# A change to a kernel

A Trainium2 kernel in raw Bass. Each change is traced through the code before it is run; then its result is given, and at the end why.

## The inputs

From the reference program:

~~~python
kernel_name = 'mk_recurrent_d1_jaxref_r8_69c168'
~~~

The reference program's inputs, by name, type and shape:

~~~text
L0_attn_x: float32 [8, 256, 128]
L0_attn_Wq: float32 [128, 128]
L0_attn_Wk: float32 [128, 128]
L0_attn_Wv: float32 [128, 128]
L0_attn_Wp: float32 [128, 128]
L0_attn_bp: float32 [128]
L0_attn_conv_w: float32 [128, 3]
L0_attn_conv_b: float32 [128]
L0_ffn_Wqkv: float32 [6, 128, 3072]
L0_ffn_q_scale: float32 [6, 64]
L0_ffn_k_scale: float32 [6, 64]
L0_ffn_Wo: float32 [6, 1024, 128]
L0_ffn_ln_g: float32 [6, 128]
L0_ffn_ln_b: float32 [6, 128]
L0_ffn_W1: float32 [6, 128, 682]
L0_ffn_b1: float32 [6, 682]
L0_ffn_W2: float32 [6, 341, 128]
L0_ffn_b2: float32 [6, 128]
~~~

## The kernel

This version passes the check below. Parts that the changes do not touch are left out, as marked.

~~~python
from contextlib import ExitStack
import numpy as np
import concourse.bass as bass
from concourse import mybir
F32 = mybir.dt.float32
F32R = mybir.dt.float32r
BF16 = mybir.dt.bfloat16
ALU = mybir.AluOpType
ACT = mybir.ActivationFunctionType
AX = mybir.AxisListType.X
P = 128
BATCHES, TOKENS, DIM = 8, 256, 128
DEPTH, HEADS, HEAD, WINDOW = 6, 16, 64, 32
INNER = HEADS * HEAD
FF = DIM * 4 * 2 // 3
QK_SCALE = 8.0
ALL = BATCHES * TOKENS
TILES = TOKENS // P
OCTET = 8 * HEAD
PAIRS = OCTET // P
CHUNKS = INNER // P
UNITS = 4
STEPS = DEPTH * BATCHES
LAG = 3
SLICES = 8
SLICE = 3 * INNER // SLICES
FF_ROWS = [min(P, FF - P * i) for i in range((FF + P - 1) // P)]
FF_N = len(FF_ROWS)
MASKED = -1.0e30
SHIFTED = TOKENS + 1
PADDED = TOKENS + 2
NORMS = 16 + TILES
SQ_SCALE = 2.0 ** 16
LN_EPS = 1e-5
LINEAR_HEAD = DIM // HEADS
TWO = 2 * TOKENS
TWOS = BATCHES // 2
TWO_TILES = TWO // P
STATE = DIM + HEADS
def build(nc, x, wq, wk, wv, wp, bp, conv_w, conv_b, wqkv, q_scale, k_scale, wo, ln_g, ln_b, w1, b1, w2,
          rotary, masks, eye, head_block, out):
    with ExitStack() as ctx:
        def sb(name, shape, dt=F32):
            return ctx.enter_context(nc.sbuf_tensor(name, shape, dt))
        def bank(name):
            return ctx.enter_context(nc.psum_tensor(name, [P, 512], F32))
        def sem(name):
            return ctx.enter_context(nc.semaphore(name))
# ... lines 49 to 102 left out
        mask_f = qk[:, 0].rearrange("p a b -> p (a b)")
        squared = squares[:].rearrange("p a b -> p (a b)")
        q_feat, k_feat = qk_rot[:, 0], qk_rot[:, 1]
        q_exp, k_exp = q_t[:, 0], q_t[:, 1]
# ... lines 107 to 114 left out
        w1_early = [staged[l % 2][:, 2 * FF * (l // 2):2 * FF * (l // 2 + 1)] for l in range(DEPTH)]
        ps_q, ps_k, ps_v, ps_qs, ps_tk, ps_po, ps_a, ps_f = (
            bank(n) for n in ("ps_q", "ps_k", "ps_v", "ps_qs", "ps_tk", "ps_po", "ps_a", "ps_f"))
        x_loaded = [sem(f"x_loaded_{p}") for p in range(TWOS)]
        eye_loaded, linear_loaded, table_loaded, mask_loaded = (
# ... lines 120 to 136 left out
        x_ready, xs_rounded, xs_ready = sem("x_ready"), sem("xs_rounded"), sem("xs_ready")
        q_done, k_done, v_done = sem("q_done"), sem("k_done"), sem("v_done")
        tq_done, tk_done, pt_done, s_done, o_done = sem("tq_done"), sem("tk_done"), sem("pt_done"), sem("s_done"), sem("o_done")
        wo_half_done, wo_done, mean_done, var_done, ff1_done, ff2_done = sem("wo_half_done"), sem("wo_done"), sem("mean_done"), sem("var_done"), sem("ff1_done"), sem("ff2_done")
        rstd_done = sem("rstd_done")
        q_squared, k_squared, v_copied, q_turned, k_turned, p_turned, exp_done, attn_copied = (
            sem(n) for n in ("q_squared", "k_squared", "v_copied", "q_turned", "k_turned", "p_turned", "exp_done", "attn_copied"))
        ssq_logged, rn_started, ln_squared, ff1_copied, gelu_done, silu_exp = (
            sem(n) for n in ("ssq_logged", "rn_started", "ln_squared", "ff1_copied", "gelu_done", "silu_exp"))
        q_scaled, k_scaled, ssq_done, ssq_clamped, rn_step, rnorm_done = (
            sem(n) for n in ("q_scaled", "k_scaled", "ssq_done", "ssq_clamped", "rn_step", "rnorm_done"))
        max_done, sub_done, sum_done, inv_done = sem("max_done"), sem("sub_done"), sem("sum_done"), sem("inv_done")
        mid_done, centered, var_ready, xn_ready, ff_mixed, final, final_step = (
            sem(n) for n in ("mid_done", "centered", "var_ready", "xn_ready", "ff_mixed", "final", "final_step"))
        q_added, k_added, q_normed, k_normed, p_normed = (
            sem(n) for n in ("q_added", "k_added", "q_normed", "k_normed", "p_normed"))
        def live(u):
            return not isinstance(u, int) or 0 <= u < UNITS * STEPS
        def live_batch(m):
            return not isinstance(m, int) or 0 <= m < STEPS
        def normed(n, j):
            return live(UNITS * n + j) or (j == 1 and live_batch(n - 2))
        def norms_before(n, j):
            u = UNITS * n + j
            return u if live(u) else UNITS * STEPS + n - STEPS
        def wait(eng, s, value):
            if not isinstance(value, int) or value > 0:
                eng.wait_ge(s, value)
        def columns(m):
            if isinstance(m, int):
                return slice(m % BATCHES * TOKENS, m % BATCHES * TOKENS + TOKENS)
            return bass.ds(m % BATCHES * TOKENS, TOKENS)
        def two(p):
            return slice(TWO * p, TWO * p + TWO)
        def by_tile(t):
            return t.rearrange("p (t c) -> p t c", c=P)
        def batch_of(m):
            return m % BATCHES if isinstance(m, int) else bass.ds(m % BATCHES, 1)
        def state(m, rows=slice(0, P), cols=slice(0, SHIFTED)):
            if isinstance(m, int):
                return x_run[rows, m % BATCHES, cols]
            return x_run[rows, bass.ds(m % BATCHES, 1), cols].rearrange("p a b -> p (a b)")
        def middle(m, cols=slice(0, SHIFTED)):
            if isinstance(m, int):
                return x_mid[:, m % 2, cols]
            return x_mid[:, bass.ds(m % 2, 1), cols].rearrange("p a b -> p (a b)")
        def span(start, size):
            return slice(start, start + size) if isinstance(start, int) else bass.ds(start, size)
        def iterations(eng, body, last_layer_differs=False):
            for n in range(LAG):
                body(n)
            if last_layer_differs:
                with eng.Fori(LAG, (DEPTH - 1) * BATCHES) as n:
                    body(n)
                with eng.Fori((DEPTH - 1) * BATCHES, STEPS - 1) as n:
                    body(n, True)
                body(STEPS - 1)
            else:
                with eng.Fori(LAG, STEPS) as n:
                    body(n)
            for n in range(STEPS, STEPS + LAG):
                body(n)
        silu_e = squares[:].rearrange("p a b -> p (a b)")
        def silu_at(n, j):
            if not isinstance(n, int) or n < STEPS:
                return []
            slot = UNITS * (n - STEPS) + j
            if 1 <= slot < BATCHES:
                return [slot - 1]
            return [BATCHES - 1] if slot == UNITS * (LAG - 1) + 2 else []
        block = ctx.enter_context(nc.Block())
        @block.sync
        def _(sp):
# ... lines 210 to 224 left out
            def layer_of(t, l):
                return t[l] if isinstance(l, int) else t[bass.ds(l, 1)].rearrange("a p c -> (a p) c")
            def load_wo(l, h):
                wait(sp, (wo_half_done, wo_done)[h], BATCHES * l)
                cols = slice(h * CHUNKS // 2 * DIM, (h + 1) * CHUNKS // 2 * DIM)
                sp.dma_start(wo_sb[:].rearrange("p c d -> p (c d)")[:, cols],
                             (wo[l] if isinstance(l, int) else layer_of(wo, l))[:, cols]).then_inc(wo_loaded[h], 16)
            def load_w1(l):
                wait(sp, ff1_done, FF_N * BATCHES * l)
                sp.dma_start(w1_sb[:], layer_of(w1, l)).then_inc(w1_loaded, 16)
            def load_w2(l):
                wait(sp, ff2_done, BATCHES * l)
                sp.dma_start(w2_sb[:].rearrange("p c d -> p (c d)"), layer_of(w2, l)).then_inc(w2_loaded, 16)
            def shift_v(n, j):
                wait(sp, v_copied, UNITS * n + j + 1)
                sp.dma_start(v_back[WINDOW:P, j, :], v_own[0:P - WINDOW, j, :]).then_inc(v_shifted[j], 16)
                if j % 2:
                    sp.dma_start(v_back[0:WINDOW, j, :], v_own[P - WINDOW:P, j - 1, :]).then_inc(v_shifted[j], 16)
# ... lines 243 to 255 left out
            def body(n, b=3, l=0, slices=True):
                if slices:
                    load_slice(n + SLICES)
                for j in range(UNITS):
                    shift_v(n, j)
                    if b == 0 and j >= 2:
                        load_wo(l, j - 2)
                    if b == 2 and j == 0:
                        load_w1(l)
                    if b == 2 and j == 2:
                        load_w2(l)
# ... lines 267 to 287 left out
        def _(pool):
# ... lines 289 to 306 left out
            def passed():
                nc.gpsimd.sem_inc(pool_passed, 1)
            def split_slice(k):
                raw = w_raw[:, span(k % 2 * SLICE, SLICE)]
                to = span(k % (2 * SLICES) * SLICE, SLICE)
                pool.wait_ge(raw_loaded, k * 16 + 16)
                passed()
                nc.gpsimd.tensor_copy(w_hi[:, to], raw).then_inc(w_rounded, 1)
                pool.wait_ge(w_rounded, k + 1)
                passed()
                nc.gpsimd.tensor_tensor(w_lo[:, to], raw, w_hi[:, to].bitcast(F32), ALU.subtract).then_inc(w_split, 1)
            for k in range(SLICES):
                split_slice(k)
            def heads(t):
                return t.rearrange("p (h d) -> p h d", d=HEAD)
            def add_halves(u, s):
                for i, scaled, added in ((0, q_scaled, q_added), (1, k_scaled, k_added)):
                    pool.wait_ge(scaled, u + 1)
                    nc.gpsimd.tensor_tensor(qk[:, s, i, :], qk[:, s, i, :], qk_rot[:, s, i, :],
                                            ALU.add).then_inc(added, 1)
            def normalise(u, s):
                pool.wait_ge(rnorm_done, u + 1)
                for i, added, normed in ((0, q_added, q_normed), (1, k_added, k_normed)):
                    pool.wait_ge(added, u + 1)
                    nc.gpsimd.tensor_tensor(heads(qk[:, s, i, :]), heads(qk[:, s, i, :]),
                                            rnorm[:, s, 8 * i:8 * i + 8].unsqueeze(2).to_broadcast([P, 8, HEAD]),
                                            ALU.mult).then_inc(normed, 1)
            def divide(u, s):
                pool.wait_ge(inv_done, u + 1)
                nc.gpsimd.tensor_tensor(heads(prob[:, s, :]), heads(prob[:, s, :]),
                                        row_inv[:, s, :].unsqueeze(2).to_broadcast([P, 8, HEAD]),
                                        ALU.mult).then_inc(p_normed, 1)
            def ff_gate(m):
                pool.wait_ge(gelu_done, m + 1)
                wait(pool, ff2_done, m)
                nc.gpsimd.tensor_tensor(ff_m[:, 0:FF_N - 1, 1:SHIFTED], ff_a[:, 0:FF_N - 1, :], ff_g[:, 0:FF_N - 1, :], ALU.mult)
                rows = slice(0, FF_ROWS[-1])
                nc.gpsimd.tensor_tensor(ff_m[rows, FF_N - 1, 1:SHIFTED], ff_a[rows, FF_N - 1, :], ff_g[rows, FF_N - 1, :],
                                        ALU.mult).then_inc(ff_mixed, 1)
            def round_x(n):
                pool.wait_ge(x_ready, n + 1)
                wait(pool, v_done, UNITS * n)
                passed()
                nc.gpsimd.tensor_copy(xs_hi[:], state(n, cols=slice(0, TOKENS))).then_inc(xs_rounded, 1)
# ... lines 351 to 354 left out
            def clear_edges():
                pool.wait_ge(bias_done, 1)
                nc.gpsimd.memset(v_back[0:WINDOW, 0:UNITS:2, :], 0.0)
                nc.gpsimd.memset(attn_t[:, :, 0:PADDED:SHIFTED], 0.0)
            def body(n, last_layer=False):
                split = n < (DEPTH - 1) * BATCHES if isinstance(n, int) else not last_layer
                for j in range(UNITS):
                    u = UNITS * n + j
                    if live(u - 3):
                        divide(u - 3, (j - 3) % 2)
                    if live(u):
                        add_halves(u, j % 2)
                    if isinstance(n, int) and u == 0:
                        clear_edges()
                    if j == 1 and live_batch(n - 3):
                        ff_gate(n - 3)
                    if j == 2 and split:
                        wait(pool, v_done, UNITS * n)
                        split_slice(n + SLICES)
                    if j == 3 and live(UNITS * (n + 1)):
                        round_x(n + 1)
                    if live(u):
                        normalise(u, j % 2)
            round_x(0)
            iterations(pool, body, last_layer_differs=True)
        @block.tensor
        def _(pe):
            def mm(o, lhs, rhs, start, stop, **kw):
                return nc.tensor.matmul(o, lhs, rhs, start=start, stop=stop, **kw)
            pe.wait_ge(memset_done, 1)
            norm_bank = (ps_qs, ps_tk, ps_po, ps_a)
            def pre_mean_of(p):
                pe.wait_ge(x_loaded[p], 16)
                mm(norm_bank[p][:], mean_w[:], x_in[:, two(p)], True, True).then_inc(pre_mean, 1)
            def pre_var_of(p):
                pe.wait_ge(pre_squared, p + 1)
                for t in range(TWO_TILES):
                    at = TWO_TILES * p + t
                    last = mm(ps_f[:, at:at + 1], squared[:, P * at:P * at + P], mean_w[:, 0:1], True, True)
                last.then_inc(pre_var, 1)
            def pre_spread_of(p):
                if p == 0:
                    pe.wait_ge(eye_loaded, 16)
                    pe.wait_ge(pre_rstd, 1)
                for t in range(TWO_TILES):
                    at = TWO_TILES * p + t
                    last = mm(norm_bank[p][:, P * t:P * t + P], rnorm[:, 0, at:at + 1].to_broadcast([P, P]), ident[:], True, True)
                last.then_inc(pre_spread, 1)
# ... lines 403 to 411 left out
            def linear_q(p):
                if p == 0:
                    pe.wait_ge(linear_loaded, 16 * 8)
                pe.wait_ge(pre_normed, p + 1)
                wait(pe, lin_q_feat, p)
                mm(ps_q[:], wqt, s_out[:, two(p)], True, True).then_inc(lin_q, 1)
            def linear_kv(p, ps, w, kept, done):
                wait(pe, kept, p)
                for t in range(TWO_TILES):
                    at = TWO * p + P * t
                    last = mm(ps[:, P * t:P * t + P], s_out[:, at:at + P], w, True, True)
                last.then_inc(done, 1)
            def linear_read(p):
                pe.wait_ge(lin_masked, p + 1)
# ... lines 426 to 433 left out
            def linear_turn(p):
                pe.wait_ge(lin_divided, p + 1)
                wait(pe, lin_mixed, p)
                for t in range(TWO_TILES):
                    last = nc.tensor.transpose(ps_tk[:, P * t:P * t + P], read[:, P * t:P * t + P], ident[:])
                last.then_inc(lin_turned, 1)
            def linear_project(p):
                if p == 0:
                    pe.wait_ge(pre_normed, TWOS - 1)
                pe.wait_ge(lin_mixed, p + 1)
                wait(pe, lin_stored, p)
                mm(ps_po[:], wpt, mixed, True, True).then_inc(lin_out, 1)
            for p in range(TWOS):
                pre_mean_of(p)
            for p in range(TWOS):
                pre_var_of(p)
            for p in range(TWOS):
                pre_spread_of(p)
            for p in range(TWOS + 1):
                if p > 0:
                    linear_state(p - 1)
                if p < TWOS:
                    linear_q(p)
                    linear_kv(p, ps_k, wkt, lin_k_feat, lin_k)
                if p > 0:
                    linear_read(p - 1)
                if p < TWOS:
                    linear_kv(p, ps_v, wvt, lin_v_kept, lin_v)
                if p > 0:
                    linear_turn(p - 1)
                    linear_project(p - 1)
            pe.wait_ge(consts_ready, 1)
            def turn_qk(u, i, s):
                ps, normed, read, done = ((ps_qs, q_normed, sub_done, tq_done), (ps_tk, k_normed, k_turned, tk_done))[i]
                wait(pe, read, u)
                pe.wait_ge(normed, u + 1)
                for c in range(PAIRS):
                    last = nc.tensor.transpose(ps[:, P * c:P * c + P], qk[:, s, i, P * c:P * c + P], ident[:])
                last.then_inc(done, 1)
            def turn_p(u, s):
                wait(pe, attn_copied, u)
                pe.wait_ge(p_normed, u + 1)
                for c in range(PAIRS):
                    last = nc.tensor.transpose(ps_po[:, P * c:P * c + P], prob[:, s, P * c:P * c + P], ident[:])
                last.then_inc(pt_done, 1)
            def project(n, j, i, ps, free, done):
                u = UNITS * n + j
                octet, tile = j // 2, j % 2
                if j == 0 and i == 0:
                    pe.wait_ge(xs_ready, n + 1)
                    pe.wait_ge(w_split, n // BATCHES * SLICES + SLICES)
                wait(pe, free, u)
                toks = slice(P * tile, P * tile + P)
                cols = span(n // BATCHES % 2 * (3 * INNER) + i * INNER + octet * OCTET, OCTET)
                mm(ps[:], xs_hi[:, toks], w_hi[:, cols], True, False)
                mm(ps[:], xs_hi[:, toks], w_lo[:, cols], False, False)
                mm(ps[:], xs_lo[:, toks], w_hi[:, cols], False, True).then_inc(done, 1)
            def scores(u, j, s):
                octet, tile = j // 2, j % 2
                pe.wait_ge(q_turned, u + 1)
                pe.wait_ge(k_turned, u + 1)
                mm(ps_qs[:], ident_b[:], mask_b[:, tile, :], True, True)
                for c in range(PAIRS):
                    for half in range(2):
                        g = 2 * c + half
                        for odd in range(2):
                            w = 2 * half + odd
                            for head in range(2):
                                rows = slice(64 * head, 64 * head + 64)
                                at = 64 * odd + WINDOW * head
                                last = mm(ps_qs[at:at + WINDOW, 64 * g:64 * g + 64],
                                          q_t[rows, s, P * c + WINDOW * w:P * c + WINDOW * w + WINDOW],
                                          k_t[rows, octet, c, WINDOW * (4 * tile + w):WINDOW * (4 * tile + w) + 64],
                                          False, True, skip_group_check=True)
                last.then_inc(s_done, 1)
            def values(u, n, j, s):
                pe.wait_ge(p_turned, u + 1)
                pe.wait_ge(v_shifted[j], (n + 1) * (32 if j % 2 else 16))
                for c in range(PAIRS):
                    for odd in range(2):
                        for head in range(2):
                            v = v_own if odd else v_back
                            o = ps_po[64 * head:64 * head + 64, P * c:P * c + P].rearrange(
                                "p (h o q) -> p h o q", h=2, o=2)[:, :, odd, :]
# ... lines 518 to 533 left out
            def ln_mean(m):
                pe.wait_ge(mid_done, m + 1)
                mm(ps_a[:, 0:TOKENS], mean_w[:], middle(m, slice(0, TOKENS)), True, True).then_inc(mean_done, 1)
            def ln_variance(m):
                pe.wait_ge(ln_squared, m + 1)
                pe.wait_ge(centered, m + 1)
                for t in range(TILES):
                    last = mm(ps_a[:, t:t + 1], lnt[:, 0, P * t:P * t + P], mean_w[:, 0:1], True, True)
                last.then_inc(var_done, 1)
            def ln_spread(n, m):
                pe.wait_ge(rnorm_done, norms_before(n, 1) + 1)
                wait(pe, ff1_copied, FF_N * m)
                for t in range(TILES):
                    last = mm(ps_f[:, P * t:P * t + P], rnorm[:, 1, 16 + t:17 + t].to_broadcast([P, P]), ident[:], True, True)
                last.then_inc(rstd_done, 1)
            def bias_fold():
                pe.wait_ge(bias_loaded, 16 * (DEPTH + 3))
                for l in range(DEPTH):
                    for half in range(2):
                        for i, rows in enumerate(FF_ROWS):
                            at = FF_N * (2 * l + half) + i
                            last = mm(ps_a[0:rows, at:at + 1], w1_early[l][:, FF * half + P * i:FF * half + P * i + rows],
                                      lnb_sb[:, l:l + 1], True, True)
                last.then_inc(bias_done, 1)
            def ff_up(m, i):
                rows = FF_ROWS[i]
                if i == 0:
                    wait(pe, x_ready, BATCHES + m)
                    pe.wait_ge(xn_ready, m + 1)
                    pe.wait_ge(w1_loaded, m // BATCHES * 16 + 16)
                else:
                    pe.wait_ge(ff1_copied, FF_N * m + i)
                mm(ps_f[0:rows, 0:TOKENS], w1_sb[:, P * i:P * i + rows], xn[:], True, True)
                mm(ps_f[0:rows, TOKENS:2 * TOKENS], w1_sb[:, FF + P * i:FF + P * i + rows], xn[:], True, True
                   ).then_inc(ff1_done, 1)
            def ff_down(m):
                if live_batch(m + 1):
                    pe.wait_ge(xn_ready, m + 2)
                else:
                    pe.wait_ge(ff1_copied, FF_N * (m + 1))
                pe.wait_ge(ff_mixed, m + 1)
                pe.wait_ge(w2_loaded, m // BATCHES * 16 + 16)
                for i, rows in enumerate(FF_ROWS):
                    rows += i == FF_N - 1
                    for late in range(2):
                        to = slice(64 * late, 64 * late + 64)
                        last = mm(ps_f[to, 0:SHIFTED], w2_sb[0:rows, i, to], ff_m[0:rows, i, 1 - late:1 - late + SHIFTED],
                                  i == 0, i == FF_N - 1, skip_group_check=True)
                last.then_inc(ff2_done, 1)
            def body(n):
                for j in range(UNITS):
                    u = UNITS * n + j
                    for i, ps, free, done in ((0, ps_q, q_squared, q_done), (1, ps_k, k_squared, k_done)):
                        if live(u):
                            project(n, j, i, ps, free, done)
                        if live(u - 2):
                            turn_qk(u - 2, i, j % 2)
                        if i == 1 and j == 0 and live_batch(n - 2):
                            ln_mean(n - 2)
                        if i == 0 and j == 1 and live_batch(n - 2):
                            ln_variance(n - 2)
                        if i == 0 and j == 2 and live_batch(n - 2):
                            ln_spread(n, n - 2)
                        if i == 0 and j == 3 and live_batch(n - 2):
                            ff_up(n - 2, 1)
                    if isinstance(n, int) and u == 0:
                        bias_fold()
                    if live(u):
                        project(n, j, 2, ps_v, v_copied, v_done)
                    if j == 2 and live_batch(n - 3):
                        ff_down(n - 3)
                    if live(u - 3):
                        turn_p(u - 3, (j - 3) % 2)
                    if live(u - 2):
                        scores(u - 2, (j - 2) % UNITS, j % 2)
                    if j == 1 and live_batch(n - 1):
                        out_projection(n - 1, 0)
                    if j == 0 and live_batch(n - 3):
                        ff_up(n - 3, 2)
                    if j == 2 and live_batch(n - 2):
                        ff_up(n - 2, 0)
                    if j == 3 and live_batch(n - 1):
                        out_projection(n - 1, 1)
                    if live(u - 3):
                        values(u - 3, n if j >= 3 else n - 1, (j - 3) % UNITS, (j - 3) % 2)
            iterations(pe, body)
        @block.scalar
        def _(act):
            nc.scalar.preload_act_table_set("natural_log_exp_and_others")
            for dst, src in ((wqt, wq), (wkt, wk), (wvt, wv), (block_sb, head_block), (conv_sb, conv_w), (convb_sb, conv_b),
                             (wpt, wp), (bp_sb, bp)):
                act.dma_start(dst, src).then_inc(linear_loaded, 16)
            def pre_square(p):
                act.wait_ge(pre_centered, p + 1)
                nc.scalar.activation(squared[:, two(p)], s_out[:, two(p)], ACT.Square).then_inc(pre_squared, 1)
            def pre_start():
                act.wait_ge(pre_stepped, 1)
                nc.scalar.activation(ssq_ln[:, 0, 0:16], ssq_c[:, 0, 0:16], ACT.Ln).then_inc(pre_logged, 1)
                act.wait_ge(pre_logged, 1)
                nc.scalar.activation(rn_0[:, 0, 0:16], ssq_ln[:, 0, 0:16], ACT.Exp, scale=-0.5).then_inc(pre_started, 1)
            def linear_exp(p, ps, turned, e, negative, exped, feat):
                act.wait_ge(turned, p + 1)
                wait(act, feat, p)
                nc.scalar.activation(e, ps[:], ACT.Relu, scale=-1.0).then_inc(negative, 1)
                act.wait_ge(negative, p + 1)
                nc.scalar.activation(e, e, ACT.Exp, scale=-1.0).then_inc(exped, 1)
            def linear_keep_v(p):
                act.wait_ge(lin_v, p + 1)
                wait(act, lin_state, p - 1)
                nc.scalar.copy(v_feat[:, p % 2, :, 0:P], by_tile(ps_v[:])).then_inc(lin_v_kept, 1)
            def linear_centre(p):
                act.wait_ge(linear_loaded, 16 * 8)
                act.wait_ge(pre_normed, p + 1)
                wait(act, lin_mixed, p)
                nc.scalar.activation(local, s_out[:, two(p)], ACT.Identity, bias=convb_sb, scale=conv_sb[:, 1:2]
                                     ).then_inc(lin_centre, 1)
            def keep_state(p):
                act.wait_ge(pre_normed, p + 1)
                for late in range(2):
                    rows = slice(64 * late, 64 * late + 64)
                    last = nc.scalar.copy(x_run[rows, 2 * p:2 * p + 2, late:late + TOKENS],
                                          s_out[rows, two(p)].rearrange("p (b t) -> p b t", b=2))
                last.then_inc(x_ready, 2)
            def linear_store(p):
                act.wait_ge(lin_out, p + 1)
                act.wait_ge(lin_conv, 2 * p + 2)
                nc.scalar.activation(s_out[:, two(p)], ps_po[:], ACT.Identity, bias=bp_sb).then_inc(lin_stored, 1)
            for p in range(TWOS):
                pre_square(p)
            pre_start()
            for p in range(TWOS + 1):
                if p > 0:
                    linear_centre(p - 1)
                if p < TWOS:
                    linear_exp(p, ps_q, lin_q, q_exp, lin_q_neg, lin_q_exp, lin_q_feat)
                    linear_exp(p, ps_k, lin_k, k_exp, lin_k_neg, lin_k_exp, lin_k_feat)
                    linear_keep_v(p)
                    keep_state(p)
                if p > 0:
                    linear_store(p - 1)
            def copy(o, i):
                return nc.scalar.copy(o, i)
            def squares_of(u, i, s):
                wait(act, ssq_done, 2 * (u - 2) + i + 1)
                act.wait_ge((q_scaled, k_scaled)[i], u + 1)
                nc.scalar.activation(squares[:, s, OCTET * i:OCTET * i + OCTET], (ps_q, ps_k)[i][:], ACT.Square
                                     ).then_inc((q_squared, k_squared)[i], 1)
            def keep_v(u, n, j):
                wait(act, o_done, u - 3)
                if j % 2 == 0:
                    wait(act, v_shifted[j + 1], 32 * n)
                act.wait_ge(v_done, u + 1)
                copy(v_own[:, j, :], ps_v[:]).then_inc(v_copied, 1)
            def keep_turned(u, j, s):
                octet, tile = j // 2, j % 2
                wait(act, s_done, u - 1)
                act.wait_ge(tq_done, u + 1)
                copy(q_t[:, s, :], ps_qs[:]).then_inc(q_turned, 1)
                act.wait_ge(tk_done, u + 1)
                copy(k_t[:, octet, :, WINDOW + P * tile:WINDOW + P * tile + P],
                     ps_tk[:].rearrange("p (c t) -> p c t", t=P)).then_inc(k_turned, 1)
            def keep_p(u, s):
                wait(act, o_done, u - 1)
                act.wait_ge(pt_done, u + 1)
                for h in range(2):
                    rows = slice(64 * h, 64 * h + 64)
                    last = copy(p_bd[rows, s, :, h, :], ps_po[rows, :].rearrange("p (g q) -> p g q", q=WINDOW))
                last.then_inc(p_turned, 1)
            def start_norms(n, j):
                c, s = norms_before(n, j), j % 2
                act.wait_ge(ssq_clamped, c + 1)
                nc.scalar.activation(ssq_ln[:, s, :], ssq_c[:, s, :], ACT.Ln).then_inc(ssq_logged, 1)
                act.wait_ge(ssq_logged, c + 1)
                nc.scalar.activation(rn_0[:, s, :], ssq_ln[:, s, :], ACT.Exp, scale=-0.5).then_inc(rn_started, 1)
            def keep_attention(u, m, j):
                octet, tile = j // 2, j % 2
                wait(act, (wo_half_done, wo_done)[octet], m)
                act.wait_ge(o_done, u + 1)
                copy(attn_t[:, PAIRS * octet:PAIRS * octet + PAIRS, 1 + P * tile:1 + P * tile + P],
                     ps_po[:].rearrange("p (c t) -> p c t", t=P)).then_inc(attn_copied, 1)
            def ln_square(m):
                act.wait_ge(centered, m + 1)
                nc.scalar.activation(lnt[:, 0, :], xc[:], ACT.Square).then_inc(ln_squared, 1)
            def ff_copy(m, i):
                rows = FF_ROWS[i]
                act.wait_ge(ff1_done, FF_N * m + i + 1)
                if i == 0:
                    wait(act, ff_mixed, m)
                    act.wait_ge(bias_ready, 1)
                at = m // BATCHES * (2 * FF_N) + i
                nc.scalar.activation(ff_a[0:rows, i, :], ps_f[0:rows, 0:TOKENS], ACT.Identity,
                                     bias=b1_sb[0:rows, span(at, 1)])
                nc.scalar.activation(ff_g[0:rows, i, :], ps_f[0:rows, TOKENS:2 * TOKENS], ACT.Identity,
                                     bias=b1_sb[0:rows, span(at + FF_N, 1)]).then_inc(ff1_copied, 1)
            def gelu(m):
                act.wait_ge(ff1_copied, FF_N * (m + 1))
                nc.scalar.activation(ff_g[:].rearrange("p a b -> p (a b)"),
                                     ff_g[:].rearrange("p a b -> p (a b)"), ACT.Gelu).then_inc(gelu_done, 1)
            def silu_start(b):
                act.wait_ge(x_ready, STEPS + b + 1)
                for late in range(2):
                    rows = slice(64 * late, 64 * late + 64)
                    last = nc.scalar.activation(silu_e[rows, columns(b)], state(b, rows, slice(late, late + TOKENS)),
                                                ACT.Exp, scale=-1.0)
                last.then_inc(silu_exp, 1)
            def body(n):
                for j in range(UNITS):
                    u = UNITS * n + j
                    if live(u - 2):
                        keep_turned(u - 2, (j - 2) % UNITS, j % 2)
                    if live(u):
                        squares_of(u, 0, j % 2)
                    if j == 0 and live(u - 3):
                        keep_p(u - 3, (j - 3) % 2)
                    if live(u):
                        squares_of(u, 1, j % 2)
                    if j > 0 and live(u - 3):
                        keep_p(u - 3, (j - 3) % 2)
                    if j == 0 and live_batch(n - 2):
                        ln_square(n - 2)
                    if j == 1 and live_batch(n - 3):
                        nc.scalar.preload_act_table_set("natural_log_exp_and_others")
                    if normed(n, j):
                        start_norms(n, j)
                    if j == 0 and live_batch(n - 3):
                        ff_copy(n - 3, 2)
                    if j >= 2 and live_batch(n - 2):
                        ff_copy(n - 2, j - 2)
                    if live(u - 2):
                        act.wait_ge(sub_done, u - 1)
                        nc.scalar.activation(prob[:, j % 2, :], prob[:, j % 2, :], ACT.Exp,
                                             scale=QK_SCALE).then_inc(exp_done, 1)
                    if live(u):
                        keep_v(u, n, j)
                    if live(u - 3):
                        keep_attention(u - 3, n if j >= 3 else n - 1, (j - 3) % UNITS)
                    if j == 0 and live_batch(n - 3):
                        gelu(n - 3)
                    for b in silu_at(n, j):
                        silu_start(b)
            iterations(act, body)
        @block.vector
        def _(dve):
            V = nc.vector
            V.memset(mean_w[:], 1.0 / P)
            V.memset(v_feat[:, :, :, P:STATE], 1.0)
            V.memset(x_run[64:P, :, 0:1], 0.0)
            V.memset(x_run[0:64, :, TOKENS:SHIFTED], 0.0)
            V.memset(ssq[:], 1.0).then_inc(memset_done, 1)
            def pre_center(p):
                dve.wait_ge(pre_mean, p + 1)
                V.tensor_tensor(s_out[:, two(p)], x_in[:, two(p)], (ps_qs, ps_tk, ps_po, ps_a)[p][:], ALU.subtract
                                ).then_inc(pre_centered, 1)
            def pre_refine():
                var, r0, a, b = (t[:, 0, 0:16] for t in (ssq_c, rn_0, rn_a, rn_b))
                dve.wait_ge(pre_var, TWOS)
                V.tensor_scalar(var, ps_f[:, 0:16], LN_EPS, None, ALU.add).then_inc(pre_stepped, 1)
                dve.wait_ge(pre_started, 1)
                V.scalar_tensor_tensor(out=a, in0=var, scalar=-0.5, in1=r0, op0=ALU.mult, op1=ALU.mult).then_inc(pre_stepped, 1)
                dve.wait_ge(pre_stepped, 2)
                V.tensor_tensor(b, a, r0, ALU.mult).then_inc(pre_stepped, 1)
                dve.wait_ge(pre_stepped, 3)
                V.scalar_tensor_tensor(out=rnorm[:, 0, 0:16], in0=b, scalar=1.5, in1=r0, op0=ALU.add, op1=ALU.mult
                                       ).then_inc(pre_rstd, 1)
            def pre_normalise(p):
                dve.wait_ge(pre_spread, p + 1)
                dve.wait_ge(pre_centered, p + 1)
                V.tensor_tensor(s_out[:, two(p)], s_out[:, two(p)], (ps_qs, ps_tk, ps_po, ps_a)[p][:], ALU.mult
                                ).then_inc(pre_normed, 1)
            def batches(t, cols):
                return t.rearrange("p (b t) -> p b t", b=2)[:, :, cols]
# ... lines 805 to 812 left out
            def linear_mask(p):
                dve.wait_ge(lin_state, p + 1)
                wait(dve, lin_read, p)
                V.tensor_tensor(masked, ps_f[:].rearrange("p (b c) -> p b c", b=2)[:, :, 0:STATE],
                                block_sb.unsqueeze(1).to_broadcast([P, 2, STATE]), ALU.mult).then_inc(lin_masked, 1)
            def linear_feature(p, ps, e, exped, feat, used, done):
                dve.wait_ge(exped, p + 1)
                wait(dve, used, p - 1)
                V.scalar_tensor_tensor(out=feat[:, p % 2], in0=ps[:], scalar=0.0, in1=e, op0=ALU.max, op1=ALU.add
                                       ).then_inc(done, 1)
            def linear_divide(p):
                dve.wait_ge(lin_read, p + 1)
                V.tensor_scalar(den, ps_f[:, TWO - HEADS * TWO_TILES:TWO], 1e-6, None, ALU.max).then_inc(lin_den, 1)
                dve.wait_ge(lin_den, 2 * p + 1)
                V.reciprocal(den_inv, den).then_inc(lin_den, 1)
# ... lines 828 to 832 left out
            def linear_mix(p):
                dve.wait_ge(lin_turned, p + 1)
                dve.wait_ge(lin_conv, 2 * p + 2)
                wait(dve, lin_out, p)
                V.tensor_tensor(mixed, ps_tk[:], local, ALU.add).then_inc(lin_mixed, 1)
            for p in range(TWOS):
                pre_center(p)
            pre_refine()
            for p in range(TWOS):
                pre_normalise(p)
            dve.wait_ge(linear_loaded, 16 * 8)
            for p in range(TWOS + 1):
                if p > 0:
                    linear_conv(p - 1)
                    linear_mask(p - 1)
                if p < TWOS:
                    linear_feature(p, ps_q, q_exp, lin_q_exp, q_feat, lin_read, lin_q_feat)
                if p > 0:
                    linear_divide(p - 1)
                if p < TWOS:
                    linear_feature(p, ps_k, k_exp, lin_k_exp, k_feat, lin_state, lin_k_feat)
                if p > 0:
                    linear_mix(p - 1)
            dve.wait_ge(eye_loaded, 16)
            dve.wait_ge(mask_loaded, 16)
            V.tensor_copy(ident_b[:], ident[:])
            V.tensor_copy(mask_b[:].rearrange("p a b -> p (a b)"), mask_f).then_inc(consts_ready, 1)
            def heads(t):
                return t.rearrange("p (h d) -> p h d", d=HEAD)
            def halves(t):
                return t.rearrange("p (h a c) -> p h a c", a=2, c=HEAD // 2)
            def rotate(n, j, i):
                u = UNITS * n + j
                s = j % 2
                tile = j % 2
                ps, done, scaled, added = ((ps_q, q_done, q_scaled, q_added), (ps_k, k_done, k_scaled, k_added))[i]
                wait(dve, (tq_done, tk_done)[i], u - 1)
                wait(dve, added, u - 1)
                dve.wait_ge(done, u + 1)
                at = n // BATCHES * (4 * TILES * HEAD) + (2 * i * TILES + tile) * HEAD
                cos = table[:, span(at, HEAD)]
                sin = table[:, span(at + TILES * HEAD, HEAD)]
                V.tensor_tensor(heads(qk[:, s, i, :]), heads(ps[:]),
                                cos.unsqueeze(1).to_broadcast([P, 8, HEAD]), ALU.mult)
                V.tensor_tensor(halves(qk_rot[:, s, i, :]), halves(ps[:])[:, :, ::-1, :],
                                sin.rearrange("p (a c) -> p a c", a=2).unsqueeze(1).to_broadcast([P, 8, 2, HEAD // 2]),
                                ALU.mult).then_inc(scaled, 1)
            def sum_squares(u, i, s):
                dve.wait_ge((q_squared, k_squared)[i], u + 1)
                V.tensor_reduce(ssq[:, s, 8 * i:8 * i + 8], heads(squares[:, s, OCTET * i:OCTET * i + OCTET]), AX,
                                ALU.add).then_inc(ssq_done, 1)
            def clamp(n, j):
                u, s = UNITS * n + j, j % 2
                if live(u):
                    dve.wait_ge(ssq_done, 2 * u + 2)
                if j == 1 and live_batch(n - 2):
                    dve.wait_ge(var_ready, n - 1)
                V.tensor_scalar(ssq_c[:, s, :], ssq[:, s, :], 1e-24, SQ_SCALE, ALU.max, ALU.mult).then_inc(ssq_clamped, 1)
            def newton_1(n, j):
                s = j % 2
                dve.wait_ge(rn_started, norms_before(n, j) + 1)
                V.scalar_tensor_tensor(out=rn_a[:, s, :], in0=ssq_c[:, s, :], scalar=-0.5, in1=rn_0[:, s, :],
                                       op0=ALU.mult, op1=ALU.mult).then_inc(rn_step, 1)
            def newton_2(n, j):
                s = j % 2
                dve.wait_ge(rn_step, 2 * norms_before(n, j) + 1)
                V.tensor_tensor(rn_b[:, s, :], rn_a[:, s, :], rn_0[:, s, :], ALU.mult).then_inc(rn_step, 1)
            def newton_3(n, j):
                u, s = UNITS * n + j, j % 2
                dve.wait_ge(rn_step, 2 * norms_before(n, j) + 2)
                wait(dve, k_normed, u - 1 if live(u) else UNITS * STEPS)
                V.scalar_tensor_tensor(out=rnorm[:, s, :], in0=rn_b[:, s, :], scalar=1.5, in1=rn_0[:, s, :],
                                       op0=ALU.add, op1=ALU.mult).then_inc(rnorm_done, 1)
            def find_max(u, s):
                dve.wait_ge(s_done, u + 1)
                V.tensor_reduce(row_max[:, s, :], heads(ps_qs[:]), AX, ALU.max).then_inc(max_done, 1)
            def less_max(u, s):
                dve.wait_ge(max_done, u + 1)
                wait(dve, pt_done, u - 1)
                V.tensor_tensor(heads(prob[:, s, :]), heads(ps_qs[:]),
                                row_max[:, s, :].unsqueeze(2).to_broadcast([P, 8, HEAD]),
                                ALU.subtract).then_inc(sub_done, 1)
            def sums(u, s):
                dve.wait_ge(exp_done, u + 1)
                V.tensor_reduce(row_sum[:, s, :], heads(prob[:, s, :]), AX, ALU.add).then_inc(sum_done, 1)
                dve.wait_ge(sum_done, u + 1)
                wait(dve, p_normed, u - 1)
                V.reciprocal(row_inv[:, s, :], row_sum[:, s, :]).then_inc(inv_done, 1)
            def after_attention(m):
                dve.wait_ge(wo_done, m + 1)
                V.tensor_tensor(middle(m), state(m), ps_a[:, 0:SHIFTED], ALU.add).then_inc(mid_done, 1)
            def ln_center(m):
                dve.wait_ge(mean_done, m + 1)
                dve.wait_ge(mid_done, m + 1)
                V.tensor_tensor(xc[:], middle(m, slice(0, TOKENS)), ps_a[:, 0:TOKENS], ALU.subtract).then_inc(centered, 1)
            def ln_var(m):
                dve.wait_ge(var_done, m + 1)
                V.tensor_scalar(ssq[:, 1, 16:NORMS], ps_a[:, 0:TILES], LN_EPS, 1.0 / SQ_SCALE, ALU.add, ALU.mult
                                ).then_inc(var_ready, 1)
            def ln_normalise(m):
                dve.wait_ge(rstd_done, m + 1)
                dve.wait_ge(centered, m + 1)
                wait(dve, ff1_done, FF_N * m)
                V.scalar_tensor_tensor(out=xn[:], in0=ps_f[:, 0:TOKENS], scalar=g_sb[:, span(m // BATCHES, 1)], in1=xc[:],
                                       op0=ALU.mult, op1=ALU.mult).then_inc(xn_ready, 1)
            def after_ff(m):
                dve.wait_ge(ff2_done, m + 1)
                dve.wait_ge(mid_done, m + 1)
                V.tensor_tensor(state(m), middle(m), ps_f[:, 0:SHIFTED], ALU.add).then_inc(x_ready, 1)
            def bias_add():
                dve.wait_ge(bias_done, 1)
                sums = ps_a[:, 0:DEPTH * 2 * FF_N].rearrange("p (a i) -> p a i", i=FF_N)
                given, folded = (t[:].rearrange("p (a i) -> p a i", i=FF_N) for t in (b1_all, b1_sb))
                V.tensor_tensor(folded[:, :, 0:FF_N - 1], given[:, :, 0:FF_N - 1], sums[:, :, 0:FF_N - 1], ALU.add)
                rows = slice(0, FF_ROWS[-1])
                V.tensor_tensor(folded[rows, :, FF_N - 1:FF_N], given[rows, :, FF_N - 1:FF_N], sums[rows, :, FF_N - 1:FF_N],
                                ALU.add).then_inc(bias_ready, 1)
            def silu(b):
                c = columns(b)
                e = silu_e[:, c]
                dve.wait_ge(silu_exp, b + 1)
                V.tensor_scalar(e, e, 1.0, None, ALU.add).then_inc(final_step, 1)
                dve.wait_ge(final_step, 4 * b + 1)
                V.reciprocal(e, e).then_inc(final_step, 1)
                dve.wait_ge(final_step, 4 * b + 2)
                for late in range(2):
                    rows = slice(64 * late, 64 * late + 64)
                    last = V.tensor_tensor(e[rows, :], e[rows, :], state(b, rows, slice(late, late + TOKENS)), ALU.mult)
                last.then_inc(final_step, 1)
                dve.wait_ge(final_step, 4 * b + 3)
                V.tensor_tensor(e, e, s_out[:, c], ALU.mult).then_inc(final_step, 1)
                dve.wait_ge(final_step, 4 * b + 4)
                V.tensor_tensor(s_out[:, c], e, x_in[:, c], ALU.add).then_inc(final, 1)
            def body(n):
                for j in range(UNITS):
                    u = UNITS * n + j
                    if live(u):
                        rotate(n, j, 0)
                    if j == 2 and live_batch(n - 2):
                        ln_normalise(n - 2)
                    if live(u):
                        rotate(n, j, 1)
                    if j == 0 and live_batch(n - 2):
                        ln_center(n - 2)
                    if j == 1 and live_batch(n - 2):
                        ln_var(n - 2)
                    if live(u):
                        sum_squares(u, 0, j % 2)
                        sum_squares(u, 1, j % 2)
                    if normed(n, j):
                        clamp(n, j)
                    if j == 2 and live_batch(n - 3):
                        after_ff(n - 3)
                    if live(u - 2):
                        find_max(u - 2, j % 2)
                    if normed(n, j):
                        newton_1(n, j)
                    if j == 3 and normed(n, j):
                        newton_2(n, j)
                        newton_3(n, j)
                    if j == 3 and live_batch(n - 1):
                        after_attention(n - 1)
                    if live(u - 2):
                        less_max(u - 2, j % 2)
                    if j != 3 and normed(n, j):
                        newton_2(n, j)
                        newton_3(n, j)
                    if live(u - 2):
                        sums(u - 2, j % 2)
                    if isinstance(n, int) and n == 0 and j == 0:
                        bias_add()
                    for b in silu_at(n, j):
                        silu(b)
            dve.wait_ge(zeros_ready, 1)
            dve.wait_ge(table_ready, 1)
            iterations(dve, body)
def rotary_tables():
    f = np.float32
    half = np.arange(0, HEAD, 2, dtype=f)
    inv_freq = f(1.0) / np.power(f(10000.0), half / f(HEAD))
    t = np.arange(TOKENS, dtype=f)
    freqs = t[:, None] * inv_freq[None, :]
    base = (half + f(0.4 * HEAD)) / f(1.4 * HEAD)
    power = (t - f(TOKENS // 2)) / f(WINDOW // 2)
    scale = np.power(base[None, :], power[:, None])
    cos, sin = np.cos(freqs), np.sin(freqs)
    both = []
    for sc in (scale, f(1.0) / scale):
        both.append(np.concatenate([cos * sc, cos * sc], -1))
        both.append(np.concatenate([-sin * sc, sin * sc], -1))
    tab = np.stack(both) * f(SQ_SCALE ** 0.5)
    return np.ascontiguousarray(tab.reshape(4, TILES, P, HEAD).transpose(2, 0, 1, 3).reshape(P, -1).astype(f))
def score_masks():
    q = np.arange(WINDOW)[:, None]
    k = np.arange(WINDOW)[None, :]
    seen = np.concatenate([k >= q, k <= q], 1)
    m = np.where(seen, 0.0, MASKED)[None, None, :, None, None, None, :]
    m = np.broadcast_to(m, (2, 2, WINDOW, TILES, PAIRS, 2, 2 * WINDOW)).copy()
    m[0, :, :, 0, :, 0, 0:WINDOW] = MASKED
    return m.reshape(P, TILES * 512).astype(np.float32)
def kernel(**inputs):
# ... lines 1034 to 1036 left out
    def turned(w):
        return np.ascontiguousarray(w.T)
# ... lines 1039 to 1060 left out
    aps = [nc.dram_tensor("in_" + k, v.shape, mybir.dt.from_np(v.dtype), kind="ExternalInput").ap()
           for k, v in arrays.items()]
    out = nc.dram_tensor("out", (P, ALL), F32, kind="ExternalOutput").ap()
# ... lines 1064 to 1068 left out
~~~

## The check

Each version is built for the chip and then run in the instruction-level simulator with its race detector on. The run must end, and the outputs must be finite and agree with the reference within bounds. A version can fail by a data race, a semaphore race, a deadlock, NaN or inf, wrong values, a read of memory that it has not written, or a refusal by the build. The simulator fills memory that was never written with NaN and refuses most reads of bytes that still belong to an earlier tile.

## Change 1, to the kernel above

~~~diff
--- before.py
+++ after.py
@@ -476,13 +476,15 @@
                 for c in range(PAIRS):
                     last = nc.tensor.transpose(ps_po[:, P * c:P * c + P], prob[:, s, P * c:P * c + P], ident[:])
                 last.then_inc(pt_done, 1)
-            def project(n, j, i, ps, free, done):
+            def project(n, j, i, ps, free, rotated, done):
                 u = UNITS * n + j
                 octet, tile = j // 2, j % 2
                 if j == 0 and i == 0:
                     pe.wait_ge(xs_ready, n + 1)
                     pe.wait_ge(w_split, n // BATCHES * SLICES + SLICES)
                 wait(pe, free, u)
+                if rotated is not None:
+                    wait(pe, rotated, u)
                 toks = slice(P * tile, P * tile + P)
                 cols = span(n // BATCHES % 2 * (3 * INNER) + i * INNER + octet * OCTET, OCTET)
                 mm(ps[:], xs_hi[:, toks], w_hi[:, cols], True, False)
@@ -583,9 +585,10 @@
             def body(n):
                 for j in range(UNITS):
                     u = UNITS * n + j
-                    for i, ps, free, done in ((0, ps_q, q_squared, q_done), (1, ps_k, k_squared, k_done)):
+                    for i, ps, free, rotated, done in ((0, ps_q, q_squared, q_scaled, q_done),
+                                                       (1, ps_k, k_squared, k_scaled, k_done)):
                         if live(u):
-                            project(n, j, i, ps, free, done)
+                            project(n, j, i, ps, free, rotated, done)
                         if live(u - 2):
                             turn_qk(u - 2, i, j % 2)
                         if i == 1 and j == 0 and live_batch(n - 2):
@@ -599,7 +602,7 @@
                     if isinstance(n, int) and u == 0:
                         bias_fold()
                     if live(u):
-                        project(n, j, 2, ps_v, v_copied, v_done)
+                        project(n, j, 2, ps_v, v_copied, None, v_done)
                     if j == 2 and live_batch(n - 3):
                         ff_down(n - 3)
                     if live(u - 3):
@@ -675,7 +678,7 @@
                 return nc.scalar.copy(o, i)
             def squares_of(u, i, s):
                 wait(act, ssq_done, 2 * (u - 2) + i + 1)
-                act.wait_ge((q_scaled, k_scaled)[i], u + 1)
+                act.wait_ge((q_done, k_done)[i], u + 1)
                 nc.scalar.activation(squares[:, s, OCTET * i:OCTET * i + OCTET], (ps_q, ps_k)[i][:], ACT.Square
                                      ).then_inc((q_squared, k_squared)[i], 1)
             def keep_v(u, n, j):
@@ -684,11 +687,13 @@
                     wait(act, v_shifted[j + 1], 32 * n)
                 act.wait_ge(v_done, u + 1)
                 copy(v_own[:, j, :], ps_v[:]).then_inc(v_copied, 1)
-            def keep_turned(u, j, s):
-                octet, tile = j // 2, j % 2
+            def keep_turned_q(u, s):
                 wait(act, s_done, u - 1)
                 act.wait_ge(tq_done, u + 1)
                 copy(q_t[:, s, :], ps_qs[:]).then_inc(q_turned, 1)
+            def keep_turned_k(u, j):
+                octet, tile = j // 2, j % 2
+                wait(act, s_done, u - 1)
                 act.wait_ge(tk_done, u + 1)
                 copy(k_t[:, octet, :, WINDOW + P * tile:WINDOW + P * tile + P],
                      ps_tk[:].rearrange("p (c t) -> p c t", t=P)).then_inc(k_turned, 1)
@@ -739,15 +744,17 @@
             def body(n):
                 for j in range(UNITS):
                     u = UNITS * n + j
-                    if live(u - 2):
-                        keep_turned(u - 2, (j - 2) % UNITS, j % 2)
                     if live(u):
                         squares_of(u, 0, j % 2)
-                    if j == 0 and live(u - 3):
-                        keep_p(u - 3, (j - 3) % 2)
+                    if live(u - 2):
+                        keep_turned_q(u - 2, j % 2)
+                    if j == 1 and live_batch(n - 3):
+                        gelu(n - 3)
                     if live(u):
                         squares_of(u, 1, j % 2)
-                    if j > 0 and live(u - 3):
+                    if live(u - 2):
+                        keep_turned_k(u - 2, (j - 2) % UNITS)
+                    if live(u - 3):
                         keep_p(u - 3, (j - 3) % 2)
                     if j == 0 and live_batch(n - 2):
                         ln_square(n - 2)
@@ -763,12 +770,12 @@
                         act.wait_ge(sub_done, u - 1)
                         nc.scalar.activation(prob[:, j % 2, :], prob[:, j % 2, :], ACT.Exp,
                                              scale=QK_SCALE).then_inc(exp_done, 1)
+                    if j == 0 and live_batch(n - 3):
+                        nc.scalar.preload_act_table_set("gelu_and_others")
                     if live(u):
                         keep_v(u, n, j)
                     if live(u - 3):
                         keep_attention(u - 3, n if j >= 3 else n - 1, (j - 3) % UNITS)
-                    if j == 0 and live_batch(n - 3):
-                        gelu(n - 3)
                     for b in silu_at(n, j):
                         silu_start(b)
             iterations(act, body)
~~~

### Trace

1. Hunks in order.
 - `project` gains `rotated` and adds `wait(pe, rotated, u)`; it touches ps_q, ps_k and semaphores q_scaled, k_scaled.
 - The PE `body` passes q_scaled/k_scaled for Q and K, and None for ps_v.
 - `squares_of` waits on q_done/k_done instead of q_scaled/k_scaled, before ACT reads ps_q/ps_k.
 - `keep_turned` splits into `keep_turned_q` (ps_qs to q_t) and `keep_turned_k` (ps_tk to k_t).
 - The ACT `body` puts squares Q before the q turn and squares K before the k turn, keeps `keep_p` in one place, and moves `gelu` from the end of j=0 to j=1.
 - `preload_act_table_set("gelu_and_others")` is added at j=0, after the softmax Exp.

2. New PE wait. Does a unit's projection still wait for both readers of its bank? For u=0, `wait` with value 0 emits nothing. For u=1, PE needs q_squared>=1 and q_scaled>=1. For u=100 both need 100; for u=191 both need 191. Each semaphore gets one increment per unit, so a new write of ps_q follows the ACT Square and both DVE multiplies of the preceding unit; q_scaled sits on the second multiply, and VectorE is strict FIFO. Write-after-read is covered without the old chain scaled -> squared.

3. The two readers of one unit. `mm(ps[:], xs_lo[:, toks], w_hi[:, cols], False, True).then_inc(done, 1)` raises q_done to u+1. DVE `rotate` does `dve.wait_ge(done, u + 1)` and then reads all 512 columns of ps_q on 128 partitions twice, incrementing q_scaled afterwards. ACT formerly did `act.wait_ge((q_scaled, k_scaled)[i], u + 1)` and so started after DVE finished. It now does `act.wait_ge((q_done, k_done)[i], u + 1)` and reads the same 512 columns.

4. Does another wait order these two reads? At u=0, ACT's `wait(act, ssq_done, 2 * (u - 2) + i + 1)` has value -3 and emits nothing; its only live wait is q_done>=1. DVE's waits are tq_done -1 and q_added -1, neither emitted, then q_done>=1. Before its loop DVE waits for zeros_ready and table_ready, and also runs the constant copies, but neither gate mentions ACT's Square. At u=100 ACT needs ssq_done>=197, which DVE raised during unit 98; DVE needs tq_done>=99 and q_added>=99. ACT's previous instructions concern unit 99 or older. In neither direction does a wait name unit 100's other read. DVE's first wait on q_squared is in `sum_squares`, after both rotations.

5. Is read against read harmless on PSUM? The Trainium skill's PSUM page says ScalarE and VectorE touching one bank and 32-partition quadrant together raise PSUM_COLLISION, reads against reads included, and that colliding reads mostly return wrong data. The footprint here is one 2 KiB bank on all four quadrants. At u=0 both engines are released by the same increment, so overlap is the likely schedule as well as an unordered one. The same holds for ps_k with k_done.

6. Do other ACT/DVE reader pairs in this kernel stay ordered, as a comparison? `linear_exp` reads ps_q on ACT, and `linear_feature` waits for `exped` before DVE reads it. ps_f passes from `ln_normalise` to `ff_copy` through xn_ready and ff1_done. ps_qs passes from `less_max` to `keep_turned_q` through sub_done and tq_done. The Q/K pair is the one the change leaves loose.

7. Could a deadlock come before that? At unit u, ACT squares Q first, needing q_done u+1. PE's project Q needs q_squared u and q_scaled u, both from unit u-1. PE then turns q for u-2, needing sub_done u-2 and q_normed u-1, from earlier trips. Project K needs k_squared u and k_scaled u. The k turn needs k_turned u-2, made by `keep_turned_k` of the previous trip. ACT next takes the q turn of u-2 (and at j=1 `gelu`), then squares K, then k_turned u-1, then `keep_p`. PE reaches `scores` and only afterwards `values`, which needs p_turned. DVE's rotate K needs tk_done u-1, raised by PE in the previous trip. No cycle appears at u=0, 100 or 191.

8. Moved `gelu`. For n=3, m=0: `ff_copy(0, 2)` runs at j=0 and gives ff1_copied>=3; gelu runs at j=1 before `start_norms`. Pool's `ff_gate(0)` at j=1 waits gelu_done>=1 before it normalises unit 13. Gelu needs ACT past squares Q of unit 13 and tq_done 12 for unit 11, both independent of that normalise. `ff_copy(1, 0)` rewrites ff_g only at j=2, later in ACT's FIFO, and it waits for ff_mixed. For n=50, m=47, live_batch is still true and gelu runs once. All 48 increments of gelu_done remain.

9. Activation tables. After the gelu preload come copies, then Square and copies at j=1, then Gelu, then the log/exp preload before Ln. ScalarE's page places cheap fillers such as copy and identity in every set. In the tail, n=49 j=0 has slot 4 and runs `silu_start(3)` with Exp after the gelu preload; the earlier order also had Exp after Gelu there, and the build puts a load before an activation that needs one. No finding is drawn.

10. Split turns. `keep_turned_k` repeats `wait(act, s_done, u - 1)`, so k_t reuse keeps its guard. q_t likewise. Neither changes an operand's shape. Squares reuse by parity s is guarded by ssq_done for u-2. The lines declaring aliases are partly left out and are not needed for the finding.

11. Weighing. No cycle, no lost increment and no illegal operand was found. Steps 3 to 5 give a fault present from u=0: ACT Square and DVE rotation read ps_q with nothing between them, repeated for ps_k on every unit. The race detector should meet this as a bank conflict before any output comparison. The remaining doubt is whether the check treats two reads as a conflict; the hardware rule counts them. The forecast is a PSUM bank conflict.

Verdict before the run: it fails with a data race (chance of passing: 10 in 100).

### Result

The version failed with a data race.

~~~text
PsumBankConflict: PSUM bank conflict (core 0): Activation READ(ps_q) and the earlier DVE READ(ps_q) both use PSUM bank 0, partitions 0-31, and nothing orders them: the earlier instruction is DVE instruction #57 and engine Activation is only synchronized with DVE instructions through #55.
Prior Instruction I-3781 : DVE TensorTensor out=[dt.float32@qk_rot_set:[[2048, 128], [1, 512]]] in=[dt.float32@ps_q_set+32:[[512, 128], [64, 8], [-32, 2], [1, 32]], dt.float32@table_set+128:[[3072, 128], [0, 8], [1, 64]]] op=AluOpType.mult  update:S[q_scaled]++1
Current Instruction I-3005 : ACT Activation wait:S[q_done]>=1 out=[dt.float32@squares_set:[[2048, 128], [1, 512]]] in=[dt.float32@ps_q_set:[[512, 128], [1, 512]], 0, 1, 0] func=ActivationFunctionType.Square  update:S[q_squared]++1
~~~

## Trying a fix

Steps 3 to 5 found this: I-3005 is ACT's Square of unit 0, waiting on q_done>=1, and I-3781, DVE #57, is rotate's second multiply. ACT is ordered only through #55. The repair makes rotate wait for the Square, for both q and k, keeping the early squares.

~~~diff
--- before.py
+++ after.py
@@ -877,4 +877,5 @@
                 wait(dve, added, u - 1)
                 dve.wait_ge(done, u + 1)
+                dve.wait_ge((q_squared, k_squared)[i], u + 1)
                 at = n // BATCHES * (4 * TILES * HEAD) + (2 * i * TILES + tile) * HEAD
                 cos = table[:, span(at, HEAD)]
~~~

Each bank now passes from PE to the Square, to both multiplies, and back to PE through q_scaled or k_scaled. The new risk is a cycle: squares K of unit u follows the q turn of u-2, which needs PE only through turn_qk, before project K and without rotate K of u. The next q_squared increment follows q_scaled u+1, so the wait is not overtaken. An ordering that the old ACT wait supplied through left-out aliases remains the doubt. Chance of passing: 83 in 100.

The patched version passed the check.

The pass bears out the missing edge and shows no deadlock from the new wait; the patched version was not run on a chip. The patch cures the fault for ps_q and ps_k alike. It rules out overlap of a bank's Square with that same bank's multiplies, which the bank does not allow anyway, and rotation now waits on ACT. By the printed waits, those on `done` in `rotate` and on `free` for Q and K become implied.

## Why change 1 failed

The deciding rule comes from both the message and the Trainium skill's PSUM page: ScalarE and VectorE on one bank and quadrant at the same time collide even as two reads, so something must order them. Before the change, ACT's wait on q_scaled or k_scaled, raised by the second multiply, kept the reads serial. The new PE wait protects only the next write of the bank. Where the reads overlap in time, a chip raises PSUM_COLLISION and mostly returns wrong data; neither version was run on one.

The trace in hindsight. The forecast was right, by the right cause. Steps 3 to 5 decided it. Step 7 is false in "DVE's rotate K needs tk_done u-1, raised by PE in the previous trip": `turn_qk(u - 2, i, j % 2)` raises tk_done to u-1 in PE's trip u, the same trip. No cycle follows, since that turn's own waits are only k_normed u-1 and k_turned u-2, and project K just before it needs only k_squared u and k_scaled u. The result settles step 11's doubt whether the check counts two reads of a bank as a conflict. The failing run stopped at unit 0's Square; the gelu move and the table preload first ran to the end in the patched version, which passed without a deadlock.

To carry over. When a change moves a PSUM reader's wait from another reader's semaphore to the producer's, check that ScalarE and VectorE reads that share a 32-partition quadrant of that bank are still ordered with each other; guarding the next TensorE write with both semaphores does not do it.
